# A change to a kernel

A Trainium2 kernel in raw Bass. Each change is traced through the code before it is run; then its result is given, and at the end why.

## The inputs

From the reference program:

~~~python
kernel_name = 'mk_flamingo_gated_d1_seqx_r4_f62d6f'
~~~

The reference program's inputs, by name, type and shape:

~~~text
x: float32 [16, 100, 512]
ctx_2048: float32 [16, 361, 512]
mask_BxS2_bf1: bool [16, 361]
g_xattn: float32 [1]
g_ffn: float32 [1]
L0_xattn_Wq: float32 [512, 512]
L0_xattn_Wk: float32 [512, 128]
L0_xattn_Wv: float32 [512, 128]
L0_xattn_Wo: float32 [512, 512]
L0_ffn_w_gate: float32 [2048, 512]
L0_ffn_w_up: float32 [2048, 512]
L0_ffn_w_down: float32 [512, 2048]
L0_ffn_ln_weight: float32 [2048]
~~~

## The kernel

This version passes the check below. Parts that the changes do not touch are left out, as marked.

~~~python
from contextlib import ExitStack
import concourse.bass as bass
from concourse import mybir
F32 = mybir.dt.float32
F32R = mybir.dt.float32r
BF16 = mybir.dt.bfloat16
U8 = mybir.dt.uint8
U16 = mybir.dt.uint16
ALU = mybir.AluOpType
ACT = mybir.ActivationFunctionType
AX_X = mybir.AxisListType.X
P = 128
B, SQ, D = 16, 100, 512
# ... lines 14 to 16 left out
G, HPG, DH = 4, 4, 32
H = G * HPG
HQ = HPG * SQ
C = D // P
CTW = C * SK + 1
F = 2048
FC = F // P
NJ = F // 512
T = B * SQ
NT, TAIL = T // P, T % P
KT = 121
KT_AT = [0, 120, 240]
KT_USED = [120, 120, 121]
UNITS = len(KT_AT) * G
PAIRS = H // 2
ROWS_S = 3 * DH + 5
ROWS = ROWS_S + 2
XG = 4
WCH = 3 * C
QCH = 1024
QN = WCH * F // QCH
MASKED = float(2 ** 100)
ROUND = float(1.5 * 2 ** 23)
# ... lines 40 to 46 stand in the diff
LATE_SLOT = 3
STEPS = B + 2
STORED_K = 2 * SKP * 4
QUANT_BYTES = QCH * 2
NORMALISE_BEHIND = {3: (0, 1), 5: (2,)}
O_TILES = (2, 3, 4, B)
BEHIND = {0: [("t", 2, 4), ("t", 2, 5), ("pv", 2, 0), ("turn", 1, 0), ("t", 2, 6), ("t", 2, 7)],
          1: [("t", 2, 8)],
          2: [("t", 2, 9), ("t", 2, 10)],
          3: [("t", 2, 11), ("pv", 2, 1)],
          4: [("t", 1, 0)],
          5: [("t", 1, 1), ("t", 1, 2), ("pv", 2, 2)],
          6: [("t", 1, 3)],
          7: []}
def flamingo_block(nc, x, ctx_t, mask, gates, wq, wk, wv, wo, w_ffn, ln_w, alibi_q, alibi_k, eye, out):
    base = (nc.sbuf_base + 31) // 32 * 32
# ... lines 63 to 74 left out
    def over(start, *specs):
        got = []
        for name, shape, dt in specs:
            got.append(at(start, name, shape, dt))
            start += size(shape, dt)
        return got, start
# ... lines 81 to 83 left out
    ones_all = new("ones_all", [P, P], F32)
    r_w = place[0]
    w_q = new("w_q", [P, WCH, F], BF16)
# ... lines 87 to 98 left out
    r_i = place[0]
    quant_in = [new(f"quant_in{i}", [P, QCH], F32) for i in range(2)]
    r_a = place[0]
    (qs_late, ks_late), r_wo = over(r_c, ("qs_late", [ROWS, G, HQ], F32R), ("ks_late", [ROWS, G, SKP], F32R))
# ... lines 103 to 106 left out
    (cth1, ctl1), e = over(r_p, ("cth1", [P, CTW], F32R), ("ctl1", [P, CTW], F32R))
    cth, ctl = [cth0, cth1], [ctl0, ctl1]
    end_a = place[0]
    (wq_f, wq_h, wq_l, xh1, abs_a0, abs_a1), e = over(
        r_w, ("wq_f", [P, C, D], F32), ("wq_h", [P, C, D], F32R), ("wq_l", [P, C, D], F32R),
        ("xh1", [P, C, HQ], F32R), ("abs_a0", [P, F], F32), ("abs_a1", [P, F], F32))
    assert e <= r_o
    (k_all,), e = over(r_w, ("k_all", [P, B, 2, SKP], F32R))
    assert e <= r_o
    qhl, e = over(r_o, *((f"qhl{i}", [P, XG, 2, HQ], F32R) for i in range(2)))
    assert e <= r_v
    abs_b = [over(r_o + i * size([P, XG, 2, HQ], F32R), (f"abs_b{i}", [P, F], F32))[0][0] for i in range(2)]
    abs_bufs = [abs_a0, abs_a1, *abs_b]
    (xl0, xl1, xt0), e = over(r_v, ("xl0", [P, C, HQ], F32R), ("xl1", [P, C, HQ], F32R), ("xt0", [SQ, XG, D], F32))
    assert e <= r_c
    (xh0, xt1), r_x = over(r_p, ("xh0", [P, C, HQ], F32R), ("xt1", [SQ, XG, D], F32))
    assert r_x <= end_a
    xh, xl = [xh0, xh1], [xl0, xl1]
    xt = [xt0, xt1]
    nm_q = new("nm_q", [SQ, 2 * H], F32R)
    nm_t = new("nm_t", [2 * H, SQ], F32R)
    row_max = [new(f"row_max{i}", [SQ, H], F32) for i in range(2)]
    inv_sum = new("inv_sum", [P, HQ], F32)
    sum_kept = new("sum_kept", [P, HQ], F32)
    log_sum = new("log_sum", [P, HQ], F32)
    assert place[0] <= nc.sbuf_usable_end
    end_all = place[0]
    (aq_f,), e = over(r_x, ("aq_f", [ROWS, G, HQ], F32))
    (mask_u, mask_r), e = over(e, ("mask_u", [B, SK], U8), ("mask_r", [B, SK], F32R))
    assert e <= end_all
    (ak_f,), e = over(r_i, ("ak_f", [ROWS, G, SKP], F32))
    assert e <= r_a
# ... lines 139 to 144 stand in the diff
    (xb0, xb1, x1_0, x1_1, xd, xq_f, xq, act0, act1, ident_b), e = over(
        r_v, ("xb0", [P, D], F32), ("xb1", [P, D], F32), ("x1_0", [P, D], F32), ("x1_1", [P, D], F32),
        ("xd", [P, D], F32), ("xq_f", [P, D], F32), ("xq", [P, C, P], BF16), ("act0", [P, 512], F32),
        ("act1", [P, 512], F32), ("ident_b", [P, P], BF16))
    assert e <= r_c
    (h, z0, z1, yq, ob0, ob1, sq_junk, y_int, lnw_halves, yq_halves), e = over(
        r_a, ("h", [P, F], F32), ("z0", [P, F], F32), ("z1", [P, F], F32), ("yq", [P, FC, P], BF16),
        ("ob0", [P, D], F32), ("ob1", [P, D], F32), ("sq_junk", [P, F // 2], F32),
        ("y_int", [P, F], BF16), ("lnw_halves", [P, F // 2], F32), ("yq_halves", [P, 8, P], BF16))
    assert e <= end_all
    xb, x1, silu_g, z, ob = [xb0, xb1], [x1_0, x1_1], [act0, act1], [z0, z1], [ob0, ob1]
    used = [0]
    def cols(n):
        used[0] += n
        assert used[0] <= small.shape[1]
        return small[:, used[0] - n:used[0]]
    gate_in, gate_t = cols(2), cols(2)
    minus_half, minus_round = cols(1), cols(1)
    round_mid, minus_mid = cols(1), cols(1)
    round_up = cols(1)
    bn6 = [cols(6 * XG) for _ in range(2)]
# ... lines 166 to 173 stand in the diff
    f_ssq, f_zmax = cols(2), cols(2)
    f_cc, f_var, f_r, f_f, f_zm, f_ym, f_yi = (cols(1) for _ in range(7))
    f_half = cols(2)
    f_qs, f_dq = [cols(1), cols(1)], [cols(1), cols(1)]
    w_g, w_u, w_dg = cols(1), cols(1), cols(1)
    q_scratch = nc.dram_tensor("q_scratch", [B, 2, P, HQ], F32, kind="Internal").ap()
    m_scratch = nc.dram_tensor("m_scratch", [B, SK], F32, kind="Internal").ap()
    x_rows = x.rearrange("b q d -> (b q) d")
    out_rows = out.rearrange("b q d -> (b q) d")
    ctx = ExitStack()
    with ctx:
        def psum(name, shape):
            return ctx.enter_context(nc.psum_tensor(name, shape, F32))
        def sem(name):
            return ctx.enter_context(nc.semaphore(name))
        bank = [psum(f"bank{i}", [P, 512]) for i in range(4)]
        wide = [psum(f"wide{i}", [P, 2, 512]) for i in range(2)]
        bank4 = [wide[0][:, 0, :], wide[0][:, 1, :], wide[1][:, 0, :], wide[1][:, 1, :]]
# ... lines 192 to 197 left out
        gate_done = sem("gate_done")
        alibi_set = sem("alibi_set")
        late_set = sem("late_set")
        mask_set = sem("mask_set")
        mask_stored = sem("mask_stored")
        wq_high, wq_low = sem("wq_high"), sem("wq_low")
        wk_high, wk_low = sem("wk_high"), sem("wk_low")
        wo_high, wo_low = sem("wo_high"), sem("wo_low")
        x_in = [sem(f"x_in{i}") for i in range(2)]
        x_first = [sem(f"x_first{i}") for i in range(XG)]
        bn_done, mv_done, var_set, rstd_set = sem("bn_done"), sem("mv_done"), sem("var_set"), sem("rstd_set")
        xn_ready, xt_done = sem("xn_ready"), sem("xt_done")
        xh_ready, xl_ready = sem("xh_ready"), sem("xl_ready")
        q_done, qh_ready, ql_ready = sem("q_done"), sem("qh_ready"), sem("ql_ready")
        q_stored = [sem(f"q_stored{i}") for i in range(2)]
        abs_loaded = [sem(f"abs_loaded{i}") for i in range(4)]
# ... lines 214 to 219 stand in the diff
        ct_in = [sem(f"ct_in{i}") for i in range(CT_BUFS)]
        cth_ready, ctl_ready = sem("cth_ready"), sem("ctl_ready")
        k_done, v_done, v_ready = sem("k_done"), sem("v_done"), sem("v_ready")
        kh_ready, kl_ready = sem("kh_ready"), sem("kl_ready")
        qk_in = [sem(f"qk_in{i}") for i in range(SLOTS)]
        s_done, s_maxed = sem("s_done"), sem("s_maxed")
        nm_split, nm_turned, nm_ready, nm_in = sem("nm_split"), sem("nm_turned"), sem("nm_ready"), sem("nm_in")
        st_done, exp_done = sem("st_done"), sem("exp_done")
        pv_done, o_ready = sem("pv_done"), sem("o_ready")
        log_ready, inv_ready, newton_step = sem("log_ready"), sem("inv_ready"), sem("newton_step")
        o_copied = sem("o_copied")
        lnw_in = sem("lnw_in")
        halves_in = sem("halves_in")
        half_sums, halves_swapped = sem("half_sums"), sem("halves_swapped")
        first_rounded, second_rounded = sem("first_rounded"), sem("second_rounded")
# ... lines 235 to 255 left out
        def abs_buffer(n):
            return n % 2 if n < ABS_EARLY else 2 + n % 2
        def abs_count(n):
            return (n if n < ABS_EARLY else n - ABS_EARLY) // 2 + 1
# ... lines 260 to 269 left out
        def _(sp):
# ... lines 271 to 323 left out
            for b in range(B):
                if b + CT_BUFS < B:
                    load_ct(b + CT_BUFS)
                if b in QK_STEPS:
                    i = QK_STEPS[b]
                    if i == 0:
                        sp.wait_ge(mask_stored, 16)
                        sp.wait_ge(alibi_set, 6)
                        for k in range(2):
                            sp.wait_ge(q_stored[k], 16 * (B // 2))
                    sp.wait_ge(kl_ready, i + 1)
                    load_qk(i)
            def attention_step(b):
                if b == 1:
                    store_max(0)
                    sp.wait_ge(kl_ready, B)
                    load_qk(LATE_SLOT)
                elif b > 2:
                    store_max(b - 1)
                if 2 <= b < B - 2:
# ... lines 344 to 349 stand in the diff
                    sp.wait_ge(x1_ready, t - 1)
                for r in range(0, P, rows):
                    sp.dma_start(xb[par][r:r + rows, :], x_rows[bass.ds(t * P, rows)]).then_inc(xb_in[par], 16)
            for b in range(1, B + 1):
                attention_step(b)
                if b == 14:
                    sp.wait_ge(pv_done, 36)
                    load_xb(0, 0)
                    load_xb(1, 1)
            sp.wait_ge(quant_done, QN)
            sp.dma_start(lnw[:, :], ln_w.rearrange("(a n) -> a n", a=1).broadcast_to([P, F])).then_inc(lnw_in, 16)
            def store_out(t, par, rows=P):
                sp.wait_ge(out_ready, t + 1)
                sp.dma_start(out_rows[bass.ds(t * P, rows)], ob[par][0:rows, :]).then_inc(out_stored[par], 16)
            def turn_y(t, rows=P):
                if not (isinstance(t, int) and t == 0):
                    sp.wait_ge(down_done, t)
                for n in range(2):
                    sp.wait_ge(y_whole[n], t + 1)
                    sp.dma_start_transpose(yq[:, 8 * n:8 * n + 8, 0:rows],
                                           y_int[0:rows, F // 2 * n:F // 2 * (n + 1)]).then_inc(y_turned[n], 16)
# ... lines 371 to 374 left out
            def turn_y_halves():
                sp.wait_ge(halves_whole, 2)
                sp.dma_start_transpose(yq_halves[:, :, :], y_int[:, 0:F // 2]).then_inc(halves_turned, 16)
            for t in range(NT + 1):
# ... lines 379 to 381 left out
                if t == 1:
                    sp.wait_ge(pv_done, B * 3)
                    for i in range(2):
                        sp.dma_start(lnw_halves[64 * i:64 * i + 64, :],
                                     ln_w.rearrange("(a n) -> a n", a=2)[i:i + 1].broadcast_to([64, F // 2])).then_inc(halves_in, 16)
# ... lines 387 to 394 left out
        def _(pool):
            def passed():
                pool.sem_inc(pool_passed, 1)
            def x_rstd(s, par, turn):
                pool.wait_ge(mv_done, (s + 1) * XG)
                passed()
                nc.gpsimd.tensor_scalar(var_eps[par][0:SQ, :], mv[par][0:SQ, 1:2 * XG:2], LN_EPS, None, ALU.add).then_inc(var_set, 1)
                pool.wait_ge(var_set, s + 1)
                nc.gpsimd.tensor_tensor(rstd[par][0:SQ, :], var_eps[par][0:SQ, :],
                                        minus_half[0:SQ, :].broadcast_to([SQ, XG]), ALU.pow).then_inc(rstd_set, 1)
            pool.wait_ge(consts_set, 1)
            for s in range(B // XG):
                x_rstd(s, s % 2, s // 2)
            def late_rows():
                pool.wait_ge(kl_ready, B)
                nc.gpsimd.tensor_copy(qs_late[96:101, :, :], qs[0][96:101, :, :]).then_inc(late_set, 1)
                nc.gpsimd.tensor_copy(ks_late[96:103, :, :], ks[0][96:103, :, :]).then_inc(late_set, 1)
                pool.wait_ge(late_set, 2)
            pool.wait_ge(rstd_set, B // XG)
            pool.wait_ge(alibi_set, 6)
            pool.wait_ge(v_done, B - 2)
            def load_quant(n):
                nc.gpsimd.dma_start(quant_in[n % 2][:, :], w_ffn[n // 2, :, n % 2 * QCH:(n % 2 + 1) * QCH]).then_inc(quant_loaded[n % 2], 16)
# ... lines 418 to 424 stand in the diff
                b = min((QUANT_BYTES * (n + 1) - 1) // STORED_K, B - 1)
                pool.wait_ge(qk_in[b % SLOTS], qk_count(b))
                nc.gpsimd.tensor_scalar(w_q[:, n // 2, n % 2 * QCH:(n % 2 + 1) * QCH], buf, -ROUND, 1.0, ALU.add, ALU.mult).then_inc(quant_done, 1)
                if n + 2 < QN:
                    pool.wait_ge(quant_done, n + 1)
                    load_quant(n + 2)
            load_quant(0)
            load_quant(1)
            late_rows()
            pool.wait_ge(w_scale_set, 1)
            for n in range(QN):
                quantise(n)
            def ln_rstd(t, rows=P):
                pool.wait_ge(ln_step, t * 2 + 2)
                passed()
                nc.gpsimd.tensor_scalar(f_ve[0:rows], f_mv[0:rows, 1:2], LN_EPS, None, ALU.add).then_inc(f_rstd_set, 1)
# ... lines 441 to 448 left out
            def weigh(t, par, blocks, rows=P):
                for j in blocks:
# ... lines 451 to 455 left out
                    nc.gpsimd.tensor_tensor(z[par][0:rows, c], h[0:rows, c], lnw[0:rows, c], ALU.mult).then_inc(z_done, 1)
            def y_first(t, par, rows=P):
# ... lines 458 to 461 left out
                nc.gpsimd.tensor_scalar(y_int[0:rows, 0:F // 2], z[par][0:rows, 0:F // 2], -ROUND, 1.0, ALU.add, ALU.mult).then_inc(y_whole[0], 1)
            def rms(t, rows=P):
                pool.wait_ge(rms_sum_set, t + 1)
                passed()
                nc.gpsimd.tensor_scalar(f_var[0:rows], f_cc[0:rows], RMS_EPS, None, ALU.add).then_inc(rms_var_set, 1)
# ... lines 467 to 498 left out
            nc.gpsimd.tensor_scalar(y_int[:, 0:512], z[0][:, 0:512], -ROUND, 1.0, ALU.add, ALU.mult).then_inc(halves_whole, 1)
        @block.scalar
        def _(act):
            def copy_high(dst, src, scale=1.0):
                return nc.scalar.activation(dst, src, ACT.Identity, scale=scale)
# ... lines 504 to 509 left out
            def load_abs(n):
                if n >= 2 and n not in (ABS_EARLY, ABS_EARLY + 1):
                    act.wait_ge(abs_done, n - 1)
                if n in (ABS_EARLY, ABS_EARLY + 1):
                    act.wait_ge(q_stored[n % 2], 16 * (B // 2))
                buf = abs_buffer(n)
                act.dma_start(abs_bufs[buf][:, :], w_ffn[n]).then_inc(abs_loaded[buf], 16)
            def sum_abs(n):
                buf = abs_buffer(n)
                act.wait_ge(abs_loaded[buf], 16 * abs_count(n))
                nc.scalar.activation(abs_bufs[buf][:, :], abs_bufs[buf][:, :], ACT.Abs,
                                     accum_out=w_abs[:, n:n + 1]).then_inc(abs_done, 1)
            def q_high(s, heads):
                for h in heads:
# ... lines 524 to 526 left out
                    copy_high(qhl[s % 2][:, :, 0, h * SQ:(h + 1) * SQ], bank4[h][:, 0:HQ].rearrange("p (b q) -> p b q", b=XG),
                              scale=float(DH) ** -0.5).then_inc(qh_ready, 1)
# ... lines 529 to 539 left out
            nc.scalar.activation(gate_t, gate_in, ACT.Tanh).then_inc(gate_done, 1)
            load_abs(0)
            load_abs(1)
            for s in range(B // XG):
                q_high(s, (0, 1))
                if s + 1 < B // XG:
                    x_high(s + 1)
                q_high(s, (2, 3))
                if s < 2:
                    for n in (2 * s, 2 * s + 1):
                        sum_abs(n)
                        load_abs(n + 2)
                if s == 2:
                    sum_abs(4)
                    nc.scalar.preload_act_table_set("natural_log_exp_and_others")
# ... lines 555 to 561 stand in the diff
                act.wait_ge(v_done, b + 1)
                copy_high(v_all[:, b, :], bank[2 + b % 2][0:KT, 0:3 * P]).then_inc(v_ready, 1)
                act.wait_ge(k_done, b + 1)
                copy_high(k_all[:, b, 0, :], bank[b % 2][:, 0:SKP]).then_inc(kh_ready, 1)
                if b in ABS_AT:
                    sum_abs(ABS_AT[b])
                if b == 0:
                    load_abs(ABS_EARLY)
            def exps(b, *units):
                for j in units:
                    act.wait_ge(st_done, b * UNITS + (j + 1))
                    if j % G == 0 and b > 0:
                        act.wait_ge(pv_done, b * 3 - (2 - j // G))
                    nc.scalar.activation(p_t[:, j, :], bank[j % 2][0:KT, 0:HQ], ACT.Exp).then_inc(exp_done, 1)
            def turned_max(b):
                act.wait_ge(nm_turned, b + 1)
                if b > 0:
                    act.wait_ge(nm_in, b * 32)
                copy_high(nm_t[:, :], wide[1][0:2 * H, 0, 400:400 + SQ]).then_inc(nm_ready, 1)
# ... lines 581 to 592 left out
            def inverse_sums(b):
                act.wait_ge(log_ready, b + 1)
                nc.scalar.activation(inv_sum[:, :], log_sum[:, :], ACT.Exp, scale=-1.0).then_inc(inv_ready, 1)
            def o_high(t, rows=P):
                if isinstance(t, int) and t < 4:
                    act.wait_ge(o_ready, O_TILES[t])
                if not (isinstance(t, int) and t == 0):
                    act.wait_ge(wo_done, t)
                for r in range(0, P, rows):
                    op = copy_high(oh[:, :, r:r + rows], o_t[:, :, bass.ds(t * P, rows)])
                op.then_inc(oh_ready, 1)
            def xq_round(t, rows=P):
                act.wait_ge(scales_ready, t + 1)
                if not (isinstance(t, int) and t == 0):
                    act.wait_ge(xq_turned, t)
                nc.scalar.activation(xq_f[0:rows, :], xd[0:rows, :], ACT.Identity, bias=round_mid[0:rows],
                                     scale=f_s[0:rows]).then_inc(xq_rounded, 1)
            def xq_out(t, rows=P):
                act.wait_ge(xq_turned, t + 1)
# ... lines 612 to 618 stand in the diff
                    log_sums(b - 3)
                    inverse_sums(b - 3)
                if 2 <= b <= B:
                    turned_max(b - 1)
                if b == B + 1:
                    xq_round(0)
                if b >= 2:
                    exps(b - 2, 6, 7)
                if b == B:
                    o_high(1)
                if b == B + 1:
# ... lines 630 to 637 stand in the diff
                    exps(b - 1, 3)
            for b in range(B):
                ctx_step(b)
                if b == 12:
                    turned_max(0)
            for b in range(1, STEPS):
                attention_step(b)
                if b == 9:
                    act.wait_ge(wo_in, 16)
                    copy_high(wo_h[:, :, :], wo_f[:, :, :]).then_inc(wo_high, 1)
                if b == B - 2:
                    act.wait_ge(wo_low, 1)
                    o_high(0)
            def silu(t, par, j, rows=P):
                if j == 0:
# ... lines 653 to 656 left out
                nc.scalar.activation(silu_g[j % 2][0:rows, :], wide[j % 2][0:rows, 0, :], ACT.Silu,
                                     scale=f_cg[par][0:rows]).then_inc(silu_done, 1)
            def square(t, n, rows):
# ... lines 660 to 664 left out
                nc.scalar.activation(sq_junk[0:rows, :], h[0:rows, F // 2 * n:F // 2 * (n + 1)], ACT.Square,
                                     accum_out=f_ssq[0:rows, n:n + 1]).then_inc(sq_done, 1)
            def y_round(t, par, n, rows=P):
                if n == 0:
                    act.wait_ge(qs_ready, t + 1)
                half = z[par][0:rows, F // 2 * n:F // 2 * (n + 1)]
                nc.scalar.activation(half, half, ACT.Identity, bias=round_up[0:rows],
                                     scale=f_qs[par][0:rows]).then_inc(y_rounded, 1)
            def y_second(t, par, rows=P):
# ... lines 674 to 676 left out
                nc.scalar.activation(y_int[0:rows, F // 2:F], z[par][0:rows, F // 2:F], ACT.Identity,
# ... lines 678 to 699 left out
            def square_halves(j):
# ... lines 701 to 705 left out
                nc.scalar.activation(sq_junk[:, c], h[:, c], ACT.Square, accum_out=f_ssq[:, j:j + 1]).then_inc(half_sums, 1)
# ... lines 707 to 715 left out
            nc.scalar.activation(z[0][:, 0:512], z[0][:, 0:512], ACT.Identity, bias=round_up, scale=f_qs[0]).then_inc(first_rounded, 1)
        @block.vector
        def _(dve):
            nc.vector.memset(minus_half, -0.5)
            nc.vector.memset(minus_round, -ROUND)
            nc.vector.memset(round_mid, ROUND + MIDDLE)
            nc.vector.memset(round_up, ROUND)
            nc.vector.memset(minus_mid, -float(MIDDLE))
            nc.vector.memset(ones_all[:, :], 1.0)
# ... lines 725 to 738 left out
            def norm_x(s, par):
                dve.wait_ge(rstd_set, s + 1)
                for k in range(XG):
                    nc.vector.tensor_scalar(xt[par][:, k, :], xt[par][:, k, :], mv[par][0:SQ, 2 * k:2 * k + 1],
                                            rstd[par][0:SQ, k:k + 1], ALU.subtract, ALU.mult).then_inc(xn_ready, 1)
# ... lines 744 to 747 left out
            def q_low(s, heads):
                for h in heads:
                    dve.wait_ge(qh_ready, s * HPG + h + 1)
                    nc.vector.scalar_tensor_tensor(
                        out=qhl[s % 2][:, :, 1, h * SQ:(h + 1) * SQ], in0=bank4[h][:, 0:HQ].rearrange("p (b q) -> p b q", b=XG),
                        scalar=float(DH) ** -0.5, in1=qhl[s % 2][:, :, 0, h * SQ:(h + 1) * SQ].bitcast(F32),
                        op0=ALU.mult, op1=ALU.subtract).then_inc(ql_ready, 1)
# ... lines 755 to 769 left out
            nc.vector.tensor_scalar(mask_r[:, :], mask_u[:, :], -1.0, MASKED, ALU.add, ALU.mult).then_inc(mask_set, 1)
            dve.wait_ge(wk_high, 1)
            nc.vector.tensor_tensor(wk_l[:, :, :], wk_f[:, :, :], wk_h[:, :, :].bitcast(F32), ALU.subtract).then_inc(wk_low, 1)
            for s in range(B // XG):
                q_low(s, (0, 1))
                if s + 1 < B // XG:
                    x_low(s + 1)
                if s + 2 < B // XG:
                    stats_x(s + 2, s % 2)
                q_low(s, (2, 3))
                if s + 2 < B // XG:
                    norm_x(s + 2, s % 2)
                if s == 2:
                    ctx_low(0)
                    constant_rows(0)
                    constant_rows(1)
            def ctx_step(b):
                if b + 1 < B:
                    ctx_low(b + 1)
# ... lines 789 to 807 stand in the diff
                if b > 0:
                    dve.wait_ge(nm_turned, b)
                nc.vector.tensor_scalar(nm_q[:, 0:H], row_max[b % 2][:, :], -1.0, None, ALU.mult).then_inc(nm_split, 1)
                dve.wait_ge(nm_split, b * 2 + 1)
                nc.vector.scalar_tensor_tensor(out=nm_q[:, H:2 * H], in0=row_max[b % 2][:, :], scalar=-1.0,
                                               in1=nm_q[:, 0:H].bitcast(F32), op0=ALU.mult, op1=ALU.subtract).then_inc(nm_split, 1)
            def normalise(b, step):
                if step == 0:
                    dve.wait_ge(inv_ready, b + 1)
                    nc.vector.tensor_tensor(log_sum[:, :], sum_kept[:, :], inv_sum[:, :], ALU.mult).then_inc(newton_step, 1)
                elif step == 1:
                    dve.wait_ge(newton_step, b * 2 + 1)
                    nc.vector.scalar_tensor_tensor(out=log_sum[:, :], in0=log_sum[:, :], scalar=2.0, in1=inv_sum[:, :],
                                                   op0=ALU.subtract, op1=ALU.mult).then_inc(newton_step, 1)
                else:
                    dve.wait_ge(newton_step, b * 2 + 2)
                    o = o_t[:, :, bass.ds(b * SQ, SQ)]
                    nc.vector.scalar_tensor_tensor(out=o, in0=o, scalar=-1.0, in1=log_sum[:, :].rearrange("p (h q) -> p h q", h=HPG),
                                                   op0=ALU.mult, op1=ALU.mult).then_inc(o_ready, 1)
# ... lines 827 to 833 left out
                        largest_scores(old, u)
                if b == 11:
                    split_max(0)
            def normalise_last():
                dve.wait_ge(o_copied, B * 2)
                nc.vector.reciprocal(inv_sum[:, :], sum_kept[:, :]).then_inc(newton_step, 1)
                dve.wait_ge(newton_step, B * 2 - 1)
                o = o_t[:, :, (B - 1) * SQ:B * SQ]
                nc.vector.tensor_tensor(o, o, inv_sum[:, :].rearrange("p (h q) -> p h q", h=HPG), ALU.mult).then_inc(o_ready, 1)
            split_max(1)
            weight_sums()
            weight_scales()
            for b in range(2, B):
                for u in range(PAIRS):
                    largest_scores(b, u)
                    if b >= 3:
# ... lines 850 to 855 stand in the diff
            def residual(t, par, turn, rows=P):
                r = slice(0, rows)
                dve.wait_ge(wo_done, t + 1)
                dve.wait_ge(xb_in[par], turn * 16 + (32 if isinstance(t, int) and t == NT else 16))
                if not (isinstance(t, int) and t < 2):
                    dve.wait_ge(x1_kept, t - 1)
                product = wide[t][:, t, :] if isinstance(t, int) and t < 2 else bank[0][:, :]
                nc.vector.scalar_tensor_tensor(out=x1[par][r, :], in0=product[r, :], scalar=gate_t[r, 0:1], in1=xb[par][r, :],
                                               op0=ALU.mult, op1=ALU.add).then_inc(x1_ready, 1)
            def x1_stats(t, par, rows=P):
                dve.wait_ge(x1_ready, t + 1)
                nc.vector.bn_stats(f_bn[0:rows], x1[par][0:rows, :]).then_inc(ln_step, 1)
            def x1_mean_var(t, rows=P):
                dve.wait_ge(ln_step, t * 2 + 1)
                dve.sem_inc(dve_passed, 1)
                nc.vector.bn_aggr(f_mv[0:rows], f_bn[0:rows]).then_inc(ln_step, 1)
# ... lines 872 to 877 left out
            def xd_largest(t, rows=P):
                r = slice(0, rows)
                dve.wait_ge(xd_ready, t + 1)
                nc.vector.tensor_reduce(f_am[r], xd[r, :], AX_X, ALU.max, apply_absolute_value=True).then_inc(scale_step, 1)
            def xq_scales(t, par, rows=P):
# ... lines 883 to 885 left out
                nc.vector.tensor_scalar(f_amc[r], f_am[r], f_rstd[r], Q_EPS, ALU.mult, ALU.max).then_inc(scale_step, 1)
                dve.wait_ge(scale_step, t * 3 + 2)
                nc.vector.reciprocal(f_inv[r], f_amc[r]).then_inc(scale_step, 1)
                nc.vector.tensor_scalar(f_cg[par][r], f_amc[r], w_g[r], None, ALU.mult).then_inc(c_ready, 1)
                dve.wait_ge(scale_step, t * 3 + 3)
                nc.vector.tensor_scalar(f_s[r], f_inv[r], f_rstd[r], 127.0, ALU.mult, ALU.mult).then_inc(scales_ready, 1)
            def h_factors(t, par, rows=P):
                r = slice(0, rows)
                nc.vector.tensor_scalar(f_c[par][r], f_amc[r], w_u[r], None, ALU.mult).then_inc(c_ready, 1)
                dve.wait_ge(c_ready, t * 3 + 2)
                nc.vector.tensor_scalar(f_c2[par][r], f_c[par][r], f_c[par][r], 1.0 / F, ALU.mult, ALU.mult).then_inc(c_ready, 1)
            def by_up(t, j, rows=P):
# ... lines 898 to 902 left out
                nc.vector.tensor_tensor(h[r, 512 * j:512 * j + 512], silu_g[j % 2][r, :], wide[j % 2][r, 1, :], ALU.mult).then_inc(h_done, 1)
            def largest(t, par, n, rows=P):
                r = slice(0, rows)
                dve.wait_ge(z_done, t * NJ + 2 * (n + 1))
                nc.vector.tensor_reduce(f_zmax[r, n:n + 1], z[par][r, F // 2 * n:F // 2 * (n + 1)], AX_X, ALU.max,
                                        apply_absolute_value=True).then_inc(zmax_done, 1)
            def mean_square(t, par, rows=P):
# ... lines 910 to 912 left out
                nc.vector.tensor_scalar(f_cc[r], f_ssq[r, 0:1], f_ssq[r, 1:2], f_c2[par][r], ALU.add, ALU.mult).then_inc(rms_sum_set, 1)
            def whole_largest(t, rows=P):
                r = slice(0, rows)
                dve.wait_ge(zmax_done, t * 2 + 2)
                nc.vector.tensor_reduce(f_zm[r], f_zmax[r], AX_X, ALU.max).then_inc(rms_step, 1)
            def h_scales(t, par, rows=P):
# ... lines 919 to 921 left out
                nc.vector.tensor_scalar(f_f[r], f_r[r], f_c[par][r], None, ALU.mult).then_inc(rms_step, 1)
                dve.wait_ge(rms_step, n + 2)
                nc.vector.tensor_scalar(f_ym[r], f_zm[r], f_f[r], Q_EPS, ALU.mult, ALU.max).then_inc(rms_step, 1)
                dve.wait_ge(rms_step, n + 3)
                nc.vector.reciprocal(f_yi[r], f_ym[r]).then_inc(rms_step, 1)
                nc.vector.tensor_scalar(f_dq[par][r], f_ym[r], w_dg[r], None, ALU.mult).then_inc(dq_ready, 1)
                dve.wait_ge(rms_step, n + 4)
                nc.vector.tensor_scalar(f_qs[par][r], f_yi[r], f_f[r], 127.0, ALU.mult, ALU.mult).then_inc(qs_ready, 1)
            def second_sublayer(t, par, rows=P):
# ... lines 931 to 933 left out
                nc.vector.scalar_tensor_tensor(out=ob[par][r, :], in0=bank[1][r, :], scalar=f_dq[par][r], in1=ob[par][r, :],
                                               op0=ALU.mult, op1=ALU.add).then_inc(out_ready, 1)
# ... lines 936 to 979 left out
            def weigh_halves(j):
# ... lines 981 to 986 left out
                nc.vector.tensor_tensor(z[0][:, c], h[:, c], lnw_halves[:, c], ALU.mult).then_inc(z_done, 1)
            def halves_joined():
                dve.wait_ge(z_done, NT * NJ + 2)
                nc.vector.tensor_reduce(f_half[:, 1:2], z[0][:, 0:F // 2], AX_X, ALU.max, apply_absolute_value=True).then_inc(half_sums, 1)
                dve.wait_ge(half_sums, 3)
                nc.vector.tensor_tensor(f_half[:, 0:1], f_ssq[:, 0:1], f_ssq[:, 1:2], ALU.add).then_inc(half_sums, 1)
                dve.wait_ge(halves_swapped, 1)
                nc.vector.tensor_tensor(f_ssq[:, 0:1], f_half[:, 0:1], bank[3][:, 0:1], ALU.add).then_inc(half_sums, 1)
                nc.vector.tensor_tensor(f_zm, f_half[:, 1:2], bank[3][:, 1:2], ALU.max).then_inc(rms_step, 1)
                dve.wait_ge(half_sums, 5)
                nc.vector.tensor_scalar(f_cc, f_ssq[:, 0:1], f_c2[0], None, ALU.mult).then_inc(rms_sum_set, 1)
            def round_halves():
                c = slice(512, 1024)
                dve.wait_ge(qs_ready, NT + 1)
                nc.vector.tensor_scalar(z[0][:, c], z[0][:, c], f_qs[0], ROUND, ALU.mult, ALU.add).then_inc(second_rounded, 1)
                dve.wait_ge(second_rounded, 1)
                dve.wait_ge(y_turned[0], NT * 16)
                nc.vector.tensor_scalar(y_int[:, c], z[0][:, c], -ROUND, 1.0, ALU.add, ALU.mult).then_inc(halves_whole, 1)
# ... lines 1005 to 1015 left out
        def _(pe):
# ... lines 1017 to 1050 left out
            def ctx_step(b):
                tile = ct[b % CT_BUFS]
                pe.wait_ge(ct_in[b % CT_BUFS], 16 * (b // CT_BUFS + 1))
                if b >= 2:
                    pe.wait_ge(v_ready, b - 1)
                for kt, k0 in enumerate(KT_AT):
                    for c in range(C):
                        mm = nc.tensor.matmul(bank[2 + b % 2][0:KT, kt * P:(kt + 1) * P], tile[:, c * SK + k0:c * SK + k0 + KT],
                                              wv_f[:, c, :], start=(c == 0), stop=(c == C - 1))
                mm.then_inc(v_done, 1)
                pe.wait_ge(ctl_ready, b + 1)
                if b >= 2:
                    pe.wait_ge(kl_ready, b - 1)
                three_pass(bank[b % 2][:, 0:SKP], [((wk_h[:, c, :], wk_l[:, c, :]),
                                                    (cth[b % 2][:, c * SK:c * SK + SKP], ctl[b % 2][:, c * SK:c * SK + SKP]))
                                                   for c in range(C)]).then_inc(k_done, 1)
# ... lines 1067 to 1073 stand in the diff
                if b == 2 and u == 1:
                    pe.wait_ge(w_scale_set, 1)
                if b > 0 or u > 1:
# ... lines 1077 to 1082 stand in the diff
                                          ks[b % SLOTS][0:ROWS_S, g, :], start=True, stop=True)
                mm.then_inc(s_done, 1)
            def scores_t(b, j):
                kt, g = divmod(j, G)
                if j == 0:
                    pe.wait_ge(nm_in, b * 32 + 32)
                    if b == 0:
                        pe.wait_ge(v_ready, B)
                        pe.wait_ge(kl_ready, B)
                if b > 0 or j > 1:
                    pe.wait_ge(exp_done, b * UNITS + (j - 1))
                nc.tensor.matmul(bank[j % 2][0:KT, 0:HQ], ks[b % SLOTS][:, g, KT_AT[kt]:KT_AT[kt] + KT], qs[b % SLOTS][:, g, :],
                                 start=True, stop=True).then_inc(st_done, 1)
            def values_and_sums(b, kt):
                n = KT_USED[kt]
                pe.wait_ge(exp_done, b * UNITS + G * (kt + 1))
# ... lines 1099 to 1107 left out
            def turn_maxima(b):
                pe.wait_ge(nm_split, b * 2 + 2)
                nc.tensor.transpose(wide[1][0:2 * H, 0, 400:400 + SQ], nm_q[:, :].bitcast(F32), ident[0:SQ, 0:SQ]).then_inc(nm_turned, 1)
# ... lines 1111 to 1119 left out
                        turn_maxima(b - old)
            pe.wait_ge(wk_low, 1)
            pe.wait_ge(pads_set, 1)
            for b in range(B):
                ctx_step(b)
                if b == 12:
                    turn_maxima(0)
                if b in SCORES_AT:
                    new, first = SCORES_AT[b]
                    for u in range(first, first + 2):
                        scores(new, u)
            for u in range(PAIRS):
                if u > 0:
                    behind(1, u)
            weight_totals()
            for b in range(2, B):
                for u in range(PAIRS):
                    scores(b, u)
                    behind(b, u)
            def attention_out(t, rows=P):
                pe.wait_ge(ol_ready, t + 1)
                if isinstance(t, int) and t == 0:
                    pe.wait_ge(wo_low, 1)
                    pe.wait_ge(s_maxed, B * PAIRS)
                elif isinstance(t, int) and t == 1:
                    pe.wait_ge(s_maxed, B * PAIRS)
                else:
                    pe.wait_ge(x1_ready, t)
                dst = wide[t][:, t, :] if isinstance(t, int) and t < 2 else bank[0][:, :]
                three_pass(dst[0:rows, :], [((oh[:, h, 0:rows], ol[:, h, 0:rows]), (wo_h[:, h, :], wo_l[:, h, :]))
                                                for h in range(HPG)]).then_inc(wo_done, 1)
            def turn_xq(t, rows=P):
                pe.wait_ge(xq_rounded, t + 1)
                dst = (wide[1][:, 0, :] if isinstance(t, int) and t == 0 else bank[2][:, :]).bitcast(BF16)
                if isinstance(t, int) and t == 0:
                    pe.wait_ge(nm_ready, B)
                    pe.wait_ge(ident_set, 1)
                low = xq_f[:, :].bitcast(BF16)
# ... lines 1158 to 1160 left out
            def gate_up(t, blocks, rows=P):
                for j in blocks:
# ... lines 1163 to 1166 left out
                    for m in range(2):
                        for c in range(C):
                            mm = nc.tensor.matmul(wide[j % 2][0:rows, m, :], xq[:, c, 0:rows],
                                                  w_q[:, m * C + c, 512 * j:512 * j + 512], start=(c == 0), stop=(c == C - 1))
                    mm.then_inc(gu_done, 1)
            def down(t, n, rows=P):
# ... lines 1173 to 1175 left out
                for k in range(8 * n, 8 * n + 8):
                    mm = nc.tensor.matmul(bank[1][0:rows, :], yq[:, k, 0:rows], w_q[:, 2 * C + k // 4, (k % 4) * D:(k % 4 + 1) * D],
# ... lines 1178 to 1215 left out
            def gate_up_halves(j):
# ... lines 1217 to 1219 left out
                for m in range(2):
                    for c in range(C):
                        for i in range(2):
                            f0 = 512 * (j + 2 * i)
                            mm = nc.tensor.matmul(wide[j][64 * i:64 * i + 64, m, :], xq[:, c, 64 * i:64 * i + 64],
# ... lines 1225 to 1233 left out
            def down_halves():
                pe.wait_ge(out_ready, NT)
                pe.wait_ge(halves_turned, 16)
                for k in range(8):
                    for i in range(2):
                        f = 8 * i + k
                        mm = nc.tensor.matmul(bank[1][0:TAIL, :], yq_halves[:, k, 64 * i:64 * i + 64],
                                              w_q[:, 2 * C + f // 4, (f % 4) * D:(f % 4 + 1) * D],
# ... lines 1242 to 1262 left out
    return rows_q.reshape(5, G, HQ), rows_k.reshape(7, G, SKP), np.eye(P, dtype=np.float32)
def kernel(x, ctx_2048, mask_BxS2_bf1, g_xattn, g_ffn, L0_xattn_Wq, L0_xattn_Wk, L0_xattn_Wv, L0_xattn_Wo,
# ... lines 1265 to 1271 left out
    wq = by_chunk(L0_xattn_Wq).reshape(P, C, G, HPG, DH).transpose(0, 1, 3, 4, 2).reshape(P, C, D)
    wo = np.asarray(L0_xattn_Wo).reshape(G, HPG, DH, D).transpose(0, 2, 1, 3).reshape(P, HPG, D)
    gate_up = [np.asarray(w).T.reshape(C, P, F) for w in (L0_ffn_w_gate, L0_ffn_w_up)]
    down = np.asarray(L0_ffn_w_down).T.reshape(C, C, P, D).transpose(0, 2, 1, 3).reshape(C, P, F)
    alibi_q, alibi_k, eye = _constants()
    given = {
# ... lines 1278 to 1282 left out
        "w_ffn": np.concatenate([*gate_up, down]),
# ... lines 1284 to 1289 left out
    out = nc.dram_tensor("out", (B, SQ, D), F32, kind="ExternalOutput").ap()
# ... lines 1291 to 1293 left out
~~~

## The check

Each version is built for the chip and then run in the instruction-level simulator with its race detector on. The run must end, and the outputs must be finite and agree with the reference within bounds. A version can fail by a data race, a semaphore race, a deadlock, NaN or inf, wrong values, a read of memory that it has not written, or a refusal by the build. The simulator fills memory that was never written with NaN and refuses most reads of bytes that still belong to an earlier tile. The race detector takes semaphore waits and drains, with what follows from them, as order. Queue order serves between TensorE's matmuls and transposes, except in the row-tile case below; on another engine it does not order a compute instruction's write after an earlier compute instruction's read, whatever the distance. It also counts as data races, when nothing orders them, two engines on one PSUM bank and 32-partition quadrant, reads included; two matmuls from different row tiles of one tiling mode into one bank and quadrant; and two Pool instructions in which different Q7 cores both read or both write the same 16 partitions, the cores being counted from each operand's start partition. A wait on an engine's compute instruction covers its earlier compute instructions. Most reads of SBUF or PSUM bytes last written under another tensor's name are refused, padding included.

## Change 1, to the kernel above

~~~diff
--- before.py
+++ after.py
@@ -40,7 +40,10 @@
 MIDDLE = 2 ** 14
 LN_EPS, Q_EPS, RMS_EPS = 1e-5, 1e-5, 1e-6
 ABS_EARLY = 6
-ABS_AT = {0: 5, 2: 6, 4: 7, 6: 8, 8: 9, 10: 10, 12: 11}
+ABS_CTX = 8
+ABS_AT = {0: 5, 2: 6, 4: 7}
+PIECES = 4
+DOWN_AT = {2: ((0, 1), (2,)), 3: ((3, 4), (5,)), 4: ((6, 7), (8,)), 5: ((9, 10), (11,)), 6: ((12,), (13,)), 7: ((14,), (15,))}
 SCORES_AT = {8 + i: (i // 4, 2 * (i % 4)) for i in range(8)}
 QK_STEPS = {5: 0, 9: 1, 13: 2}
 SLOTS = 4
@@ -139,6 +142,8 @@
     (wo_f, wo_h, wo_l), e = over(
         r_wo, ("wo_f", [P, HPG, D], F32), ("wo_h", [P, HPG, D], F32R), ("wo_l", [P, HPG, D], F32R))
     assert e <= r_i
+    abs_c, e = over(r_wo, ("abs_c0", [P, F], F32), ("abs_c1", [P, F], F32))
+    assert e <= r_i
     (oh, ol), e = over(r_wo, ("oh", [P, HPG, P], F32R), ("ol", [P, HPG, P], F32R))
     (lnw,), e = over(r_i, ("lnw", [P, F], F32))
     assert e <= r_a
@@ -166,8 +171,9 @@
     mv = [cols(2 * XG) for _ in range(2)]
     var_eps = [cols(XG) for _ in range(2)]
     rstd = [cols(XG) for _ in range(2)]
-    w_abs = cols(WCH)
-    w_sum, w_mean, w_scale = cols(3), cols(3), cols(3)
+    w_abs, down_abs = cols(ABS_CTX), cols((WCH - ABS_CTX) * PIECES)
+    w_sum, w_mean, w_scale = cols(2), cols(2), cols(2)
+    down_sum, down_mean, down_scale = cols(1), cols(1), cols(1)
     f_bn, f_mv, f_ve, f_rstd = cols(6), cols(2), cols(1), cols(1)
     f_am, f_amc, f_inv, f_s = cols(1), cols(1), cols(1), cols(1)
     f_cg, f_c, f_c2 = [cols(1), cols(1)], [cols(1), cols(1)], [cols(1), cols(1)]
@@ -214,6 +220,9 @@
         abs_done = sem("abs_done")
         wstat = sem("wstat")
         w_total = sem("w_total")
+        down_loaded = [sem(f"down_loaded{i}") for i in range(2)]
+        down_piece, down_stat, down_total = sem("down_piece"), sem("down_stat"), sem("down_total")
+        down_scale_set = sem("down_scale_set")
         w_scale_set = sem("w_scale_set")
         quant_loaded = [sem(f"quant_loaded{i}") for i in range(2)]
         quant_step, quant_done = sem("quant_step"), sem("quant_done")
@@ -344,6 +353,7 @@
                     sp.wait_ge(st_done, (b - 1) * UNITS)
                     load_qk(b + 2)
                 if b == 8:
+                    sp.wait_ge(down_piece, (WCH - ABS_CTX) * PIECES)
                     sp.dma_start(wo_f[:, :, :], wo).then_inc(wo_in, 16)
             def load_xb(t, par, rows=P):
                 if not (isinstance(t, int) and t < 2):
@@ -418,7 +428,12 @@
             def quantise(n):
                 buf = quant_in[n % 2][:, :]
                 pool.wait_ge(quant_loaded[n % 2], (n // 2 + 1) * 16)
-                nc.gpsimd.tensor_scalar(buf, buf, w_scale[:, n // 8:n // 8 + 1], ROUND, ALU.mult, ALU.add).then_inc(quant_step, 1)
+                if n < ABS_CTX * 2:
+                    scale = w_scale[:, n // 8:n // 8 + 1]
+                else:
+                    pool.wait_ge(down_scale_set, 1)
+                    scale = down_scale
+                nc.gpsimd.tensor_scalar(buf, buf, scale, ROUND, ALU.mult, ALU.add).then_inc(quant_step, 1)
                 pool.wait_ge(quant_step, n * 2 + 1)
                 nc.gpsimd.tensor_scalar(buf, buf, ROUND + 1.0, ROUND - 1.0, ALU.min, ALU.max).then_inc(quant_step, 1)
                 pool.wait_ge(quant_step, n * 2 + 2)
@@ -555,7 +570,7 @@
                     act.wait_ge(pads_set, 1)
                     split_ctx(0)
             def ctx_step(b):
-                if ABS_EARLY < ABS_AT.get(b, WCH) + 1 < WCH:
+                if ABS_EARLY < ABS_AT.get(b, ABS_CTX) + 1 < ABS_CTX:
                     load_abs(ABS_AT[b] + 1)
                 if b + 1 < B:
                     split_ctx(b + 1)
@@ -612,7 +627,24 @@
                 turned = (wide[1][:, 0, :] if isinstance(t, int) and t == 0 else bank[2][:, :]).bitcast(U16)
                 nc.scalar.activation(xq[:, :, 0:rows], turned[:, 0:C * P].rearrange("p (c n) -> p c n", c=C)[:, :, 0:rows],
                                      ACT.Identity, bias=minus_mid).then_inc(xq_ready, 1)
+            def load_down(n):
+                if n < 2:
+                    act.wait_ge(kl_ready, B)
+                else:
+                    act.wait_ge(down_piece, (n - 1) * PIECES)
+                act.dma_start(abs_c[n % 2][:, :], w_ffn[ABS_CTX + n]).then_inc(down_loaded[n % 2], 16)
+            def down_sums(pieces):
+                for i in pieces:
+                    n, k = divmod(i, PIECES)
+                    act.wait_ge(down_loaded[n % 2], 16 * (n // 2 + 1))
+                    c = abs_c[n % 2][:, k * F // PIECES:(k + 1) * F // PIECES]
+                    nc.scalar.activation(c, c, ACT.Abs, accum_out=down_abs[:, i:i + 1]).then_inc(down_piece, 1)
+                    if k == PIECES - 1 and n + 2 < WCH - ABS_CTX:
+                        load_down(n + 2)
             def attention_step(b):
+                if b == 1:
+                    load_down(0)
+                    load_down(1)
                 if b >= 2:
                     exps(b - 2, 4, 5)
                 if b >= 3:
@@ -630,8 +662,12 @@
                     xq_out(0)
                 if b >= 2:
                     exps(b - 2, 8, 9, 10, 11)
+                if b in DOWN_AT:
+                    down_sums(DOWN_AT[b][0])
                 if b <= B:
                     exps(b - 1, 0, 1, 2)
+                if b in DOWN_AT:
+                    down_sums(DOWN_AT[b][1])
                 if 2 <= b <= B:
                     keep_pv(b - 2)
                 if b <= B:
@@ -789,19 +825,29 @@
                 dve.wait_ge(kh_ready, b + 1)
                 nc.vector.tensor_tensor(k_all[:, b, 1, :], bank[b % 2][:, 0:SKP], k_all[:, b, 0, :].bitcast(F32), ALU.subtract).then_inc(kl_ready, 1)
             def weight_sums():
-                dve.wait_ge(abs_done, WCH)
-                nc.vector.tensor_reduce(w_sum, w_abs.rearrange("p (m c) -> p m c", m=3), AX_X, ALU.add).then_inc(wstat, 1)
+                dve.wait_ge(abs_done, ABS_CTX)
+                nc.vector.tensor_reduce(w_sum, w_abs.rearrange("p (m c) -> p m c", m=2), AX_X, ALU.add).then_inc(wstat, 1)
+            def down_sums():
+                dve.wait_ge(down_piece, (WCH - ABS_CTX) * PIECES)
+                nc.vector.tensor_reduce(down_sum, down_abs, AX_X, ALU.add).then_inc(down_stat, 1)
+            def down_scales():
+                dve.wait_ge(down_total, 1)
+                nc.vector.tensor_scalar(down_mean, wide[1][:, 1, 403:404], 1.0 / (D * F), Q_EPS, ALU.mult, ALU.max).then_inc(down_stat, 1)
+                dve.wait_ge(down_stat, 2)
+                nc.vector.reciprocal(down_scale, down_mean).then_inc(down_scale_set, 1)
+                dve.wait_ge(gate_done, 1)
+                nc.vector.tensor_scalar(w_dg, down_mean, gate_t[:, 1:2], 1.0 / 127.0, ALU.mult, ALU.mult).then_inc(down_stat, 1)
             def weight_scales():
                 dve.wait_ge(w_total, 1)
-                nc.vector.tensor_scalar(w_mean, wide[1][:, 1, 400:403], 1.0 / (D * F), Q_EPS, ALU.mult, ALU.max).then_inc(wstat, 1)
+                nc.vector.tensor_scalar(w_mean, wide[1][:, 1, 400:402], 1.0 / (D * F), Q_EPS, ALU.mult, ALU.max).then_inc(wstat, 1)
                 dve.wait_ge(wstat, 2)
                 nc.vector.reciprocal(w_scale, w_mean).then_inc(w_scale_set, 1)
                 nc.vector.tensor_scalar(w_g, w_mean[:, 0:1], 1.0 / 127.0, None, ALU.mult).then_inc(wstat, 1)
                 nc.vector.tensor_scalar(w_u, w_mean[:, 1:2], 1.0 / 127.0, None, ALU.mult).then_inc(wstat, 1)
-                dve.wait_ge(gate_done, 1)
-                nc.vector.tensor_scalar(w_dg, w_mean[:, 2:3], gate_t[:, 1:2], 1.0 / 127.0, ALU.mult, ALU.mult).then_inc(wstat, 1)
             def largest_scores(b, u):
                 dve.wait_ge(s_done, b * PAIRS + (u + 1))
+                if (b, u) == (8, 3):
+                    down_scales()
                 nc.vector.tensor_reduce(row_max[b % 2][:, 2 * u:2 * u + 2], wide[u % 2][0:SQ, :, 0:SK], AX_X, ALU.max).then_inc(s_maxed, 1)
             def split_max(b):
                 dve.wait_ge(s_maxed, b * PAIRS + PAIRS)
@@ -850,6 +896,8 @@
                         for step in NORMALISE_BEHIND.get(u, ()):
                             normalise(b - 3, step)
                 split_max(b)
+                if b == 7:
+                    down_sums()
                 if b == 10:
                     dve.wait_ge(wo_high, 1)
                     nc.vector.tensor_tensor(wo_l[:, :, :], wo_f[:, :, :], wo_h[:, :, :].bitcast(F32), ALU.subtract).then_inc(wo_low, 1)
@@ -1067,7 +1115,10 @@
             def weight_totals():
                 pe.wait_ge(wstat, 1)
                 pe.wait_ge(s_maxed, 2 * PAIRS)
-                nc.tensor.matmul(wide[1][:, 1, 400:403], ones_all[:, :], w_sum, start=True, stop=True).then_inc(w_total, 1)
+                nc.tensor.matmul(wide[1][:, 1, 400:402], ones_all[:, :], w_sum, start=True, stop=True).then_inc(w_total, 1)
+            def down_totals():
+                pe.wait_ge(down_stat, 1)
+                nc.tensor.matmul(wide[1][:, 1, 403:404], ones_all[:, :], down_sum, start=True, stop=True).then_inc(down_total, 1)
             def scores(b, u):
                 if u == 0:
                     pe.wait_ge(qk_in[b % SLOTS], qk_count(b))
@@ -1077,6 +1128,8 @@
                     pe.wait_ge(s_maxed, b * PAIRS + (u - 1))
                 if b > 0 and u == 1:
                     pe.wait_ge(nm_ready, b)
+                if (b, u) == (8, 3):
+                    down_totals()
                 for k in range(2):
                     g, h = divmod(2 * u + k, HPG)
                     mm = nc.tensor.matmul(wide[u % 2][0:SQ, k, 0:SKP], qs[b % SLOTS][0:ROWS_S, g, h * SQ:(h + 1) * SQ],
~~~

### Trace

1. Hunks in order.
- Constants: `ABS_CTX = 8`, `ABS_AT` cut to sums 5, 6, 7, `PIECES = 4`, and table `DOWN_AT`.
- SBUF: `abs_c0`, `abs_c1` ([P, 2048] F32) laid from `r_wo`, over `wo_f` and `wo_h`.
- Columns: `w_abs` 12 to 8, `down_abs` 16, `w_sum`/`w_mean`/`w_scale` 3 to 2, three single `down_*` columns.
- Semaphores: six more (`down_loaded` twice, `down_piece`, `down_stat`, `down_total`, `down_scale_set`).
- SP: the `wo_f` load waits for `down_piece` 16.
- Pool: `quantise` takes `down_scale` from n = 16.
- ACT: the `load_abs` guard; new `load_down` and `down_sums`; calls in `attention_step`.
- DVE: `weight_sums` over 8; `down_sums` after `split_max(7)`; `down_scales` inside `largest_scores(8, 3)`.
- PE: `weight_totals` on columns 400:402; `down_totals` on column 403 of `wide[1][:, 1]` before `scores(8, 3)`.

2. Columns of `small`. The printed `cols` calls sum to 150 before: 57 through `bn6`, 89 through `rstd`, 110 through `w_scale`, 150 at `w_dg`. After, 21 becomes 8 + 16 + 6 + 3 = 33, so 162. The width of `small` stands in a line left out, so its assertion cannot be tested. Byte growth on printed lines is nil.

3. The abs chain. Chunks 0 to 3 are gate, 4 to 7 up, 8 to 11 down. Sums 0 to 4 run in the q phase, 5 at b = 0, 6 at b = 2, 7 at b = 4. The guard `ABS_EARLY < ABS_AT.get(b, ABS_CTX) + 1 < ABS_CTX`: b = 0 gives 6, false; b = 2 gives 7, true, `load_abs(7)`; b = 4 gives 8, false; elsewhere 9, false. `load_abs(6)` remains at b = 0. Eight increments meet `dve.wait_ge(abs_done, ABS_CTX)`. The reduce views [P, 8] as [P, 2, 4] into [P, 2]. Consistent.

4. Removed increment. `wstat` used to end at 5 and now ends at 4. Printed waits ask for 1 (PE) and 2 (DVE). Nothing printed asks for 5.

5. Does `load_down(0)` overwrite live bytes? The buffers take 16 KiB from `r_wo`, inside the 24 KiB of the wo set, which ends by `r_i`. The area belonged to the context phase. `act.wait_ge(kl_ready, B)` follows the last DVE subtraction, hence `kh_ready` 16, `k_done` 16, the earlier PE value matmuls and the splits that fed the key matmuls. SP uses the same wait for `load_qk(LATE_SLOT)` from `r_c`. The exact left-out layout cannot be checked; every context reader visible is covered.

6. Pieces. `DOWN_AT` lists 0 to 15 in order over steps 2 to 7. Piece 0: n = 0, k = 0, waits `down_loaded[0]` 16, columns 0:512. Piece 3 ends n = 0 and calls `load_down(2)`, which waits `down_piece` (2-1)*4 = 4, so buffer 0 is finished. Piece 7 calls `load_down(3)`, waiting 8. Piece 8 waits `down_loaded[0]` 32; piece 15 reads columns 1536:2048 of buffer 1. Each semaphore has one transfer in flight. The bytes read were written by DMA under the `abs_c` names. Abs on ScalarE is in every table set by the Trainium skill's ScalarE page.

7. Handover to `wo_f`. SP step 8 waits `down_piece` 16, so both buffers are done before the load. `wo_h`, over `abs_c1`, is written by ACT after `wo_in` 16, hence after that. `oh`/`ol` come later still.

8. Can the new waits form a cycle? DVE after `split_max(7)` waits `down_piece` 16. Piece 15 on ACT comes after `exps(6, 0, 1, 2)` in step 7, which need PE `scores_t(6, 0..2)`, placed behind u = 4 and 5 of loop 7. Those need `s_maxed` of batch 7, which DVE gives before stopping, and `nm_in` for batch 6, from SP step 7. PE's `down_totals` waits `down_stat` 1, issued by DVE before `largest_scores(8, 0)`. SP step 8 has issued `load_qk(10)` before its new wait, and ACT needs `wo_in` only at step 9. No edge leads back.

9. `scores(8, 3)` order. The wait is `s_maxed` 8*8 + 2 = 66, so `largest_scores(8, 1)`, the last reader of `wide[1]`, is finished. Then `down_totals` writes column 403, then the score matmuls write columns 0:SKP of the same bank with `start=True`. Is column 403 lost? The context slices end near 361, and `SKP` is likely below 400, since the passing kernel puts its transposes at column 400 of `wide[1]`. The Trainium skill's PSUM page states that a first matmul clears only status bits over the bank, and unwritten bytes keep data readable by VectorE. The total survives.

10. Bank conflict on `wide[1][:, 1]`? DVE waits `s_done` 68 before `down_scales`; that increment is on the last score matmul of u = 3, so `down_totals` is done too. The next PE write there is `scores(8, 5)`, which waits `s_maxed` 64 + 4 = 68, an increment issued by DVE after the read of 403. `scores(8, 4)` uses `wide[0]`. `turned_max` reads `wide[1][.., 0, ..]`, another bank. Row tiles agree: 128 rows against 101, both the full array height.

11. `down_scales` itself. `down_stat` goes 1 (sum), 2 (mean), 3 (`w_dg`); the reciprocal waits 2. One PSUM input, SBUF output: legal. `w_dg` is read much later by `h_scales`, after many DVE self-waits such as `nm_split` that cover it. `gate_done` is waited for in its new place.

12. Pool. n = 0 to 15 index `w_scale` 0 or 1; n = 16 to 23 wait `down_scale_set` 1, given in DVE loop 8. What Pool gives after that wait, `quant_done` and `ol_ready` among it, is needed by the other engines only after loop 8, so the wait delays but does not block. `w_q` bytes still follow `qk_in` as before.

13. Weighing. No fault was followed to an end. The riskiest access is the DVE read of column 403 after a `start=True` matmul in that bank; `s_done` 68 before it and `s_maxed` 68 after it enclose it, and the bytes stay. Residual doubt lies in left-out lines: the width of `small`, the layout at `r_wo`, and any wait on `wstat` or `abs_done`. The forecast is a pass.

Verdict before the run: it passes the check (chance of passing: 79 in 100).

### Result

The version passed the check. It also gave the right result on a Trainium2 chip.

## Why change 1 passed

A near version failed with a data race:

~~~text
PsumBankConflict: PSUM bank conflict (core 0): PE WRITE(wide1) and the earlier DVE READ(wide1) both use PSUM bank 7, partitions 0-31, and nothing orders them: the earlier instruction is DVE instruction #234 and engine PE is only synchronized with DVE instructions through #233.
Prior Instruction I-2788 : DVE TensorReduce wait:S[s_done]>=66 out=[dt.float32@row_max0_96_set+2:[[16, 100], [1, 2]]] in=[dt.float32@wide1_set:[[1024, 100], [512, 2], [1, 361]]] op=AluOpType.max axis=AxisListType.X  update:S[s_maxed]++1
[cut]
~~~

From that version to this one:

~~~diff
--- before.py
+++ after.py
@@ -847,4 +847,6 @@
             def largest_scores(b, u):
                 dve.wait_ge(s_done, b * PAIRS + (u + 1))
+                if (b, u) == (8, 3):
+                    down_scales()
                 nc.vector.tensor_reduce(row_max[b % 2][:, 2 * u:2 * u + 2], wide[u % 2][0:SQ, :, 0:SK], AX_X, ALU.max).then_inc(s_maxed, 1)
             def split_max(b):
@@ -897,6 +899,4 @@
                 if b == 7:
                     down_sums()
-                if b == 8:
-                    down_scales()
                 if b == 10:
                     dve.wait_ge(wo_high, 1)
@@ -1129,4 +1129,6 @@
                 if b > 0 and u == 1:
                     pe.wait_ge(nm_ready, b)
+                if (b, u) == (8, 3):
+                    down_totals()
                 for k in range(2):
                     g, h = divmod(2 * u + k, HPG)
@@ -1188,6 +1190,4 @@
                     scores(b, u)
                     behind(b, u)
-                    if (b, u) == (8, 2):
-                        down_totals()
             def attention_out(t, rows=P):
                 pe.wait_ge(ol_ready, t + 1)
~~~

The easiest place to break is the new PE write of column 403 in `wide[1][:, 1]`. That bank holds batch 8's u = 1 scores, which DVE still has to reduce.

`down_totals()` sits in `scores(8, 3)` after `pe.wait_ge(s_maxed, b * PAIRS + (u - 1))`, that is 64 + 2 = 66. The 66th increment comes from `largest_scores(8, 1)`, so that read of `wide[1]` is over.

The near version issued `down_totals()` after `scores(8, 2)`, whose wait reached only 64 + 1 = 65. The message names this gap: the DVE TensorReduce that waits `s_done` >= 66 reads `wide1`, and PE is synchronized only through DVE instruction #233, while the read is #234. Column 403 lies outside the 361 columns read, but it shares bank 7. The check counts two engines on one bank and quadrant; the Trainium skill's PSUM page says that such a collision is a hardware error, even at disjoint columns.

In the passing version `down_scales()` reads after `s_done` 68, and the next PE write to `wide[1]`, `scores(8, 5)`, waits for `s_maxed` 68, which DVE gives after that read. The u = 3 matmuls with `start=True` spare column 403: by the PSUM page they clear status bits, not data.

The trace in hindsight. The forecast was right. Step 9 decided it: the wait recounts to 8*8 + 2 = 66, the increment that the near version lacked. Step 10 closed the later side, with `s_done` 68 before the read of column 403 and `s_maxed` 68 before the next write. Step 8's walk through the new waits agrees with a run that ended.

Left-out lines carried part of the load: the width of `small` in step 2, the layout at `r_wo` in step 5, and the value of `SKP` in step 9, inferred from the transposes at column 400. The pass settles that 162 columns fit and that the simulator saw no unordered overlap at `r_wo`; the chip run separately gave the right result.

To carry over. When a small matmul is slipped into spare columns of a PSUM bank that other work cycles through, check that the wait already passed on PE at that exact point covers the last read of the whole bank, and that the next write to it waits for the new read.
